# A change to a kernel

A Trainium2 kernel in Tile for eight cores. Each change is traced through the code before it is run; then its result is given, and at the end why.

## The inputs

From the reference program:

~~~python
kernel_name = 'mk_sandwich_d1_jaxref_r4_a4320f'
~~~

The reference program's inputs, by name, type and shape, before any split over the cores:

~~~text
L0_attn_x: bfloat16 [4, 1024, 256]
L0_attn_c_attn_w: bfloat16 [768, 256]
L0_attn_c_attn_b: bfloat16 [768]
L0_attn_q2l_w: bfloat16 [32, 16]
L0_attn_q2l_b: bfloat16 [32]
L0_attn_kv2l_w: bfloat16 [32, 16]
L0_attn_kv2l_b: bfloat16 [32]
L0_attn_l2o_w: bfloat16 [16, 32]
L0_attn_l2o_b: bfloat16 [16]
L0_attn_wqk_w: bfloat16 [32, 32]
L0_attn_wqk_b: bfloat16 [32]
L0_attn_cproj_w: bfloat16 [256, 256]
L0_attn_cproj_b: bfloat16 [256]
L0_ffn_w_qkv: bfloat16 [256, 768]
L0_ffn_w_o: bfloat16 [256, 256]
L0_ffn_g1: bfloat16 [256]
L0_ffn_b1: bfloat16 [256]
L0_ffn_wg: bfloat16 [256, 8]
L0_ffn_w1: bfloat16 [8, 256, 1024]
L0_ffn_bb1: bfloat16 [8, 1024]
L0_ffn_w2: bfloat16 [8, 1024, 256]
L0_ffn_bb2: bfloat16 [8, 256]
L0_ffn_g2: bfloat16 [256]
L0_ffn_b2: bfloat16 [256]
~~~

## The kernel

This version passes the check below.

~~~python
import contextlib
import ml_dtypes
import numpy as np
import concourse.bass as bass
from concourse import mybir
from concourse.kernels.custom_comms.operand import DstId, remote_transfer
from concourse.libnrt import PhysicalAddress, get_dma_mask_from_physical, logical_to_physical_core_id
BF = mybir.dt.bfloat16
F32 = mybir.dt.float32
ACT = mybir.ActivationFunctionType
ALU = mybir.AluOpType
AX = mybir.AxisListType
P = 128
NEG = -1.0e30
LIMIT = (60.0 * 4.0) ** 2
def input_shard_spec():
    return {"L0_attn_x": (("core_a", "core_b"), None, None)}
def _consts():
    bf = ml_dtypes.bfloat16
    cols, names, off = [], {}, 0
    def add(name, a):
        nonlocal off
        full = np.zeros((P, a.shape[1]), np.float32)
        full[: a.shape[0]] = a
        names[name] = (off, a.shape[0], a.shape[1])
        off += a.shape[1]
        cols.append(full)
    i = np.arange(P)
    add("ident", np.eye(P))
    add("i32rep", np.tile(np.eye(32), (1, 8)))
    isl = np.zeros((32, P))
    isl[:, 0:32] = np.eye(32)
    isl[:, 64:96] = np.eye(32)
    add("islot", isl)
    add("bm32", np.kron(np.eye(8), np.ones((16, 32))))
    for p in range(2):
        wm = np.zeros((P, P))
        ks = np.zeros((P, P))
        for s in range(2):
            h = 2 * p + s
            wm[32 * h : 32 * h + 32, 64 * s : 64 * s + 64] = 1.0
            ks[32 * h : 32 * h + 32, 64 * s : 64 * s + 32] = np.eye(32)
        add(f"wm{p}", wm)
        add(f"ks{p}", ks)
    ncrit = off
    mqk = np.where(i[None, :] <= i[:, None], 0.0, NEG)
    for j in range(2):
        a = np.zeros((P, P))
        m = np.zeros((P, P))
        for b in (0, 64):
            a[b : b + 64, 64 * j : 64 * j + 64] = np.eye(64)
            m[b : b + 64] = mqk[64 * j : 64 * j + 64]
        add(f"id64_{j}", a)
        add(f"mk64_{j}", m)
    for j in range(4):
        a = np.zeros((P, P))
        m = np.zeros((P, P))
        for b in range(0, P, 32):
            a[b : b + 32, 32 * j : 32 * j + 32] = np.eye(32)
            m[b : b + 32] = mqk[32 * j : 32 * j + 32]
        add(f"id32_{j}", a)
        add(f"mk32_{j}", m)
    add("ones", np.ones((P, P)))
    add("i16rep", np.tile(np.eye(16), (1, 8)))
    add("bm16", np.kron(np.eye(8), np.ones((16, 16))))
    add("hsel", (np.arange(P)[:, None] // 32 == np.arange(4)[None, :]) * (np.arange(P)[:, None] % 32 < 16) * 1.0)
    cb = np.concatenate(cols, 1).astype(bf)
    L, T = 32, 1024
    inv = (1.0 / 10000.0 ** (np.arange(0, L, 2, dtype=np.float32) / np.float32(L))).astype(np.float32)
    fr = np.outer(np.arange(T, dtype=np.float32), inv).astype(np.float32)
    cos = np.repeat(np.cos(fr), 2, -1).T
    sin = np.repeat(np.sin(fr), 2, -1).T
    rot = np.zeros((32, 32))
    for a in range(16):
        rot[2 * a, 2 * a + 1] = -1.0
        rot[2 * a + 1, 2 * a] = 1.0
    rotT = np.kron(np.eye(4), rot.T)
    kb = np.zeros((P, 1))
    kb[32] = kb[96] = 1.0
    c4, s4 = np.tile(cos, (4, 1)), np.tile(sin, (4, 1))
    cf = np.concatenate([rotT, kb, c4[:, :512], s4[:, :512], c4[:, 512:], s4[:, 512:]], 1).astype(np.float32)
    return cb, names, ncrit, cf
def _phys(logical, node):
    return logical_to_physical_core_id(logical, node, trn_type="TRN2")
def kernel(tc, ins, outs):
    nc = tc.nc
    out = outs[0]
    cb_np, cnames, ncrit, cf_np = _consts()
    cb_d = nc.inline_tensor(cb_np, name="const_bf")
    cf_d = nc.inline_tensor(cf_np, name="const_f32")
    pid = nc.partition_id()
    hh = pid % 2
    V, S, G, PE = nc.vector, nc.scalar, nc.gpsimd, nc.tensor
    mm = PE.matmul
    with contextlib.ExitStack() as st:
        cp = st.enter_context(tc.tile_pool(name="cp", bufs=1))
        wp = st.enter_context(tc.tile_pool(name="wp", bufs=2))
        ptp = st.enter_context(tc.tile_pool(name="ptp", bufs=2))
        ps_s = st.enter_context(tc.tile_pool(name="ps_s", bufs=3, space=bass.MemoryType.PSUM))
        ps_m = st.enter_context(tc.tile_pool(name="ps_m", bufs=1, space=bass.MemoryType.PSUM))
        ps_o = st.enter_context(tc.tile_pool(name="ps_o", bufs=1, space=bass.MemoryType.PSUM))
        def psm(shape, dt=F32, name="m"):
            return ps_m.tile(shape, dt, tag="m", name=name)
        def pss(shape, dt=F32, name="s"):
            return ps_s.tile(shape, dt, tag="s", name=name)
        psr = pss
        def load(shape, src, dt=BF, eng=None, name=None):
            t = cp.tile(shape, dt, name=name)
            (eng or nc.sync).dma_start(out=t[:], in_=src)
            return t
        col = lambda n: ins["L0_attn_" + n].rearrange("(n o) -> n o", o=1)
        xr = ins["L0_attn_x"][0].rearrange("(t p) c -> p t c", p=P)
        x_sb = cp.tile([P, 8, 256], BF, name="x_sb")
        nc.sync.dma_start(out=x_sb[:, 0:4, :], in_=xr[:, 0:4, :])
        q2l = load([32, 16], ins["L0_attn_q2l_w"][:, :], name="q2l", eng=nc.scalar)
        kv2l = load([32, 16], ins["L0_attn_kv2l_w"][:, :], name="kv2l", eng=nc.scalar)
        cb = cp.tile([P, cb_np.shape[1]], BF, name="cb")
        nc.scalar.dma_start(out=cb[:, 0:ncrit], in_=cb_d[:, 0:ncrit])
        C = {k: cb[0:r, o : o + n] for k, (o, r, n) in cnames.items()}
        caw = ins["L0_attn_c_attn_w"].rearrange("(j n) c -> n j c", j=3)
        wn = cp.tile([P, 3, 256], BF, name="wn")
        nc.sync.dma_start(out=wn[:], in_=caw[bass.ds(hh * 128, 128), :, :])
        wqk = load([32, 32], ins["L0_attn_wqk_w"][:, :], name="wqk", eng=nc.scalar)
        bqkv = cp.tile([P, 3], BF, name="bqkv")
        cab = ins["L0_attn_c_attn_b"].rearrange("(j n) -> n j", j=3)
        nc.scalar.dma_start(out=bqkv[:], in_=cab[bass.ds(hh * 128, 128), :])
        lb = cp.tile([32, 4], BF, name="lb")
        for j, n in enumerate(("q2l_b", "kv2l_b", "wqk_b")):
            nc.scalar.dma_start(out=lb[:, j : j + 1], in_=col(n))
        cf = cp.tile([P, cf_np.shape[1]], F32, tag="late", name="cf")
        nc.sync.dma_start(out=cf[:, 0:1153], in_=cf_d[:, 0:1153])
        l2o = load([16, 32], ins["L0_attn_l2o_w"][:, :], name="l2o", eng=nc.scalar)
        nc.scalar.dma_start(out=lb[0:16, 3:4], in_=col("l2o_b"))
        nc.sync.dma_start(out=cb[:, ncrit:], in_=cb_d[:, ncrit:])
        nc.sync.dma_start(out=x_sb[:, 4:8, :], in_=xr[:, 4:8, :])
        nc.sync.dma_start(out=cf[:, 1153:2177], in_=cf_d[:, 1153:2177])
        tabs = [(cf[:, 129:641], cf[:, 641:1153]), (cf[:, 1153:1665], cf[:, 1665:2177])]
        rotT, kb1 = cf[:, 0:128], cf[:, 128:129]
        cpw = cp.tile([P, 2, 2, 128], BF, name="cpw")
        cproj = ins["L0_attn_cproj_w"].rearrange("(o p) c -> p o c", p=P)
        nc.sync.dma_start(out=cpw[:, :, 0, :], in_=cproj[:, :, bass.ds(hh * 128, 128)])
        nc.sync.dma_start(out=cpw[:, :, 1, :], in_=cproj[:, :, bass.ds((1 - hh) * 128, 128)])
        row = lambda n: ins["L0_" + n].rearrange("(o n) -> o n", o=1).to_broadcast([P, 256])
        vecs = cp.tile([P, 5, 256], BF, name="vecs")
        nc.sync.dma_start(out=vecs[:, 4, :], in_=row("attn_cproj_b"))
        wqkv = ins["L0_ffn_w_qkv"].rearrange("(k p) (j n) -> p k j n", p=P, j=3)
        w2n = cp.tile([P, 2, 3, 128], BF, name="w2n")
        for k in range(2):
            nc.sync.dma_start(out=w2n[:, k], in_=wqkv[:, k, :, bass.ds(hh * 128, 128)])
        wo = cp.tile([P, 2, 256], BF, name="wo")
        nc.sync.dma_start(out=wo[:, 0, :], in_=ins["L0_ffn_w_o"][bass.ds(hh * 128, 128), :])
        nc.sync.dma_start(out=wo[:, 1, :], in_=ins["L0_ffn_w_o"][bass.ds((1 - hh) * 128, 128), :])
        for j, n in enumerate(("g1", "b1", "g2", "b2")):
            nc.sync.dma_start(out=vecs[:, j, :], in_=row("ffn_" + n))
        wg = load([P, 2, 8], ins["L0_ffn_wg"].rearrange("(k p) e -> p k e", p=P), name="wg")
        bb1n = load([64, 128], ins["L0_ffn_bb1"].rearrange("e (f p) -> (e f) p", p=P), name="bb1n")
        bb2 = load([8, 256], ins["L0_ffn_bb2"][:, :], name="bb2")
        w1 = cp.tile([P, 8, 2, 1024], BF, name="w1")
        w2 = cp.tile([P, 8, 8, 256], BF, name="w2")
        for e in range(8):
            nc.sync.dma_start(out=w1[:, e], in_=ins["L0_ffn_w1"][e].rearrange("(k p) f -> p k f", p=P))
            nc.sync.dma_start(out=w2[:, e], in_=ins["L0_ffn_w2"][e].rearrange("(k p) n -> p k n", p=P))
        nhalf = cp.tile([P, 8], F32, name="nhalf")
        G.memset(nhalf[:], -0.5)
        wqkT2 = cp.tile([32, 2, 64], BF, name="wqkT2")
        G.memset(wqkT2[:], 0.0)
        yo1 = [cp.tile([P, 512], BF, name=f"yo1_{c}") for c in range(2)]
        yo2 = [cp.tile([P, 256], BF, name=f"yo2_{c}") for c in range(2)]
        gath = nc.dram_tensor("gath", [2, 4, 512, 256], BF)
        tcc = st.enter_context(
            tc.collective(
                replica_groups=[list(range(8))],
                shared_outs=[t[:] for t in (*yo1, *yo2)] + [gath[:, :, :, :]],
                sems=6,
            )
        )
        sems = tcc.sems
        def arms(fn):
            for arm in tc.SwitchCoreId([mybir.EngineType.Pool], n=256):
                fn(arm, arm.logical % 8)
        def send(arm, rank_to, sem, src, dst):
            tgt = _phys(arm.logical - arm.logical % 8 + rank_to, arm.node_id_4)
            mask = get_dma_mask_from_physical(arm.pa.phys, tgt)
            pa = PhysicalAddress.from_phys(tgt)
            tcc.remote_dma_fused(
                [
                    remote_transfer(
                        dst_ids=[DstId(rid=pa.rid, pnc=pa.pnc)],
                        dma_engine_mask=mask,
                        remote_sem=sem.sem,
                        src=src,
                        dst=dst,
                    )
                ]
            )
            return bin(mask).count("1")
        def ln_stats(src_list):
            n = len(src_list)
            mv = wp.tile([P, 4, 2], F32, tag="mv", bufs=3, name="mv")
            rs = wp.tile([P, 4], F32, tag="rs", bufs=3, name="rs")
            for i, s in enumerate(src_list):
                bs = wp.tile([P, 6], F32, tag="bs", bufs=4, name="bs")
                V.bn_stats(out=bs[:], in_=s)
                V.bn_aggr(out=mv[:, i, :], in_=bs[:])
            G.tensor_scalar(out=rs[:, 0:n], in0=mv[:, 0:n, 1], scalar1=1e-5, scalar2=None, op0=ALU.add)
            G.tensor_tensor(out=rs[:, 0:n], in0=rs[:, 0:n], in1=nhalf[:, 0:n], op=ALU.pow)
            return mv, rs
        def norm(dst, src, mv, rs, i, eng=None):
            (eng or V).tensor_scalar(out=dst, in0=src, scalar1=mv[:, i, 0:1], scalar2=rs[:, i : i + 1], op0=ALU.subtract, op1=ALU.mult)
        def trans4(dst, srcs, ps=None):
            t = (ps or psr)([P, 512], BF)
            for i, s in enumerate(srcs):
                PE.transpose(t[:, i * 128 : i * 128 + 128], s, C["ident"])
            V.tensor_copy(out=dst, in_=t[:, 0 : 128 * len(srcs)])
        def transpose_to(dst, src, r, n):
            t = psr([P, P], BF)
            PE.transpose(t[0:n, 0:r], src, C["ident"][0:r, 0:r])
            V.tensor_copy(out=dst, in_=t[0:n, 0:r])
        def rep(src, r, n, k):
            t = cp.tile([r, k, n], BF, name=nc.make_name("rep", add_next_id=True))
            V.tensor_copy(out=t[:], in_=src.unsqueeze(1).to_broadcast([r, k, n]))
            return t
        def blk(lhs, rhs, mask, n, name):
            t = psr([P, 256])
            mm(t[:, 0:n], lhs, rhs, start=True, stop=True)
            o = cp.tile([P, n], BF, name=name)
            V.tensor_tensor(out=o[:], in0=t[:, 0:n], in1=mask, op=ALU.mult)
            return o
        def comb(j, b, n, name):
            o = cp.tile([P, 2, n], BF, name=name)
            r = cp.tile([P, 2, n], BF, name=name + "r") if n == 256 else None
            t = psr([P, 2, 256])
            for k in range(2):
                mm(t[:, k, 0:n], wn[:, j, k * 128 : k * 128 + 128], b[:], start=True, stop=True)
            V.tensor_copy(out=o[:], in_=t[:, :, 0:n])
            if r is not None:
                tv = t[:].rearrange("p k (a two) -> p (k a) two", two=2)
                rv = r[:].rearrange("p k (a two) -> p (k a) two", two=2)
                S.mul(out=rv[:, :, 0], in_=tv[:, :, 1], mul=-1.0)
                S.copy(out=rv[:, :, 1], in_=tv[:, :, 0])
            return o, r
        f2 = lambda t: t[:].rearrange("p a b -> p (a b)")
        rq = rep(q2l[:], 32, 16, 8)
        rk = rep(kv2l[:], 32, 16, 8)
        bq = blk(f2(rq), C["i32rep"], C["bm32"], 256, "bq")
        bk = blk(f2(rk), C["i32rep"], C["bm32"], 256, "bk")
        wqkT = cp.tile([32, 32], BF, name="wqkT")
        transpose_to(wqkT[:], wqk[:], 32, 32)
        V.tensor_copy(out=wqkT2[:, :, 0:32], in_=wqkT[:].unsqueeze(1).to_broadcast([32, 2, 32]))
        wqT, wqTr = comb(0, bq, 256, "wqT")
        wkT, wkTr = comb(1, bk, 256, "wkT")
        ba = cp.tile([P, 4], F32, name="ba")
        bb = cp.tile([P, 4], F32, name="bb")
        t = psr([P, 8])
        for qk, b in enumerate((bq, bk)):
            for m in range(2):
                j = 2 * qk + m
                mm(t[:, j : j + 1], b[:, m * 128 : m * 128 + 128], bqkv[:, qk : qk + 1], start=True, stop=False)
                mm(t[:, j : j + 1], C["i32rep"][:, 0:128], lb[:, qk : qk + 1], start=False, stop=True)
        V.tensor_copy(out=ba[:], in_=t[:, 0:4])
        t = psr([P, 8])
        mm(t[:, 0:4], rotT, ba[:], start=True, stop=True)
        V.tensor_copy(out=bb[:], in_=t[:, 0:4])
        wsp = [blk(C["i32rep"][:, 0:128], f2(wqkT2), C[f"wm{p}"], 128, f"wsp{p}") for p in range(2)]
        qb = cp.tile([P, 1], F32, name="qb")
        t = psr([P, 8])
        mm(t[:, 0:1], C["islot"], lb[:, 2:3], start=True, stop=True)
        V.tensor_copy(out=qb[:], in_=t[:, 0:1])
        qa1 = cp.tile([P, 4, 1024], BF, name="qa1")
        ka1 = cp.tile([P, 4, 1024], BF, name="ka1")
        va1 = cp.tile([P, 8, 8, 17], BF, name="va1")
        qa2 = cp.tile([P, 2, 1024], BF, name="qa2")
        ka2 = cp.tile([P, 2, 1024], BF, name="ka2")
        va2 = cp.tile([P, 8, 8, 17], BF, name="va2")
        xnTs = []
        def norm1(c):
            xn = wp.tile([P, 4, 256], BF, tag="xn", name="xn")
            for i2 in (0, 2):
                mv, rs = ln_stats([x_sb[:, 4 * c + i2 + i, :] for i in range(2)])
                for i in range(2):
                    norm(xn[:, i2 + i, :], x_sb[:, 4 * c + i2 + i, :], mv, rs, i)
            xnT = wp.tile([P, 2, 512], BF, tag="xT", name="xnT")
            for k in range(2):
                trans4(xnT[:, k, :], [xn[:, i, k * 128 : k * 128 + 128] for i in range(4)])
            xnTs.append(xnT)
        def qk1(c, m):
            cs = slice(c * 512, c * 512 + 512)
            xnT = xnTs[c]
            for qk, (wa, wb) in enumerate(((wqT, wqTr), (wkT, wkTr))):
                t = pss([P, 2, 512], name="pj")
                ts = []
                for r, (w, tab, bias) in enumerate(((wa, tabs[c][0], ba), (wb, tabs[c][1], bb))):
                    for k in range(2):
                        mm(t[:, r, :], w[:, k, m * 128 : m * 128 + 128], xnT[:, k, :], start=(k == 0), stop=(k == 1))
                    tt = wp.tile([P, 512], BF, tag="rt", bufs=3, name="rt")
                    j = 2 * qk + m
                    V.scalar_tensor_tensor(out=tt[:], in0=t[:, r, :], scalar=bias[:, j : j + 1], in1=tab, op0=ALU.add, op1=ALU.mult)
                    ts.append(tt)
                t = pss([P, 2, 512], name="pj2")
                for p in range(2):
                    w = wsp[p][:] if qk == 0 else C[f"ks{p}"]
                    mm(t[:, p, :], w, ts[0][:], start=True, stop=False)
                    mm(t[:, p, :], w, ts[1][:], start=False, stop=True)
                S.activation(out=(qa1 if qk == 0 else ka1)[:, 2 * m : 2 * m + 2, cs], in_=t[:], func=ACT.Identity, bias=(qb[:] if qk == 0 else kb1))
        def v1(c):
            t = psr([P, 4, 128], name="v1")
            for i in range(4):
                for k in range(2):
                    mm(t[:, i, :], xnTs[c][:, k, i * 128 : i * 128 + 128], wvT[:, k, :], start=(k == 0), stop=(k == 1))
            V.tensor_tensor(
                out=va1[:, 4 * c : 4 * c + 4, :, 0:16],
                in0=t[:].rearrange("p i (h d) -> p i h d", d=16),
                in1=bvb[:].rearrange("p (h d) -> p h d", d=16).unsqueeze(1).to_broadcast([P, 4, 8, 16]),
                op=ALU.add,
            )
        class Attn:
            def __init__(self, qa, ka, va, loc, kd, scale, rows, ids, mks, name):
                self.qa, self.ka, self.va, self.loc, self.kd, self.scale = qa, ka, va, loc, kd, scale
                self.rows, self.ids, self.mks, self.name = rows, ids, mks, name
                self.yr = {}
            def maxima(self, c, hg):
                cs = slice(c * 512, c * 512 + 512)
                qa, ka, kd = self.qa, self.ka, self.kd
                ng = c + 1
                mx = wp.tile([P, 4, 4, 2], F32, tag="mx", name="mx")
                for i in range(4):
                    qt = 4 * c + i
                    for g in range(ng):
                        n = min(512, (qt + 1) * 128 - 512 * g)
                        for h2 in range(0, 4, 2):
                            t = pss([P, 2, 512], name="sr")
                            pos = []
                            for e in range(2):
                                a, b = self.loc(4 * hg + h2 + e)
                                pos.append(b)
                                mm(t[:, e, 0:n], qa[b : b + kd, a, qt * 128 : qt * 128 + 128], ka[b : b + kd, a, g * 512 : g * 512 + n], start=True, stop=True, skip_group_check=True)
                            if g == c:
                                kk = P // len(self.ids)
                                for w, mk in zip(self.ids, self.mks):
                                    for e, b in enumerate(pos):
                                        mm(t[:, e, n - 128 : n], w[b : b + kk, :], mk[b : b + kk, :], start=False, stop=True, skip_group_check=True)
                            j = self.rows[1]
                            V.tensor_reduce(out=mx[:, i, j[h2] : j[h2 + 1] + 1 : j[h2 + 1] - j[h2], g], in_=t[:, :, 0:n], axis=AX.X, op=ALU.max)
                            yield
                nm = wp.tile([P, 4, 4], BF, tag="nm", name="nm")
                V.tensor_reduce(out=nm[:], in_=mx[:, :, :, 0:ng], axis=AX.X, op=ALU.max, negate=True)
                t = psm([4, 512], BF, name="nmT")
                for i in range(4):
                    PE.transpose(t[:, i * 128 : i * 128 + 128], nm[:, i, :], C["ident"])
                mr = wp.tile([4, 512], BF, tag="mr", name="mr")
                V.tensor_copy(out=mr[:], in_=t[:])
                for pr, a0, j0, n in self.rows[0](hg):
                    nc.sync.dma_start(out=qa[pr : pr + 1, a0 : a0 + n, cs], in_=mr[j0 : j0 + n, :])
            def probs(self, c, hg):
                qa, ka, va, kd = self.qa, self.ka, self.va, self.kd
                if hg == 0:
                    self.yr[c] = wp.tile([P, 4, 128], BF, tag="yr", name="yr")
                yr = self.yr[c]
                nf = 4 * c
                W = nf * 512 + 1280
                doff = [nf * 512 + o for o in (0, 512, 896, 1152)]
                po = ps_o.tile([P, 4, 4, 17], F32, tag="o", name="po")
                for h2 in range(0, 4, 2):
                    locs = [self.loc(4 * hg + h2 + e) for e in range(2)]
                    pt = ptp.tile([P, 2, 4 * 512 + 1280], BF, tag="pt", name="pt")
                    off = 0
                    groups = [[(kb, 0)] for kb in range(nf)] + [[(nf, 0)], [(nf + 1, 128)], [(nf + 2, 256), (nf + 3, 384)]]
                    for grp in groups:
                        t = pss([P, 2, 512], name="st")
                        w = 0
                        for kb, q0 in grp:
                            n = 512 - q0
                            for e, (a, b) in enumerate(locs):
                                mm(
                                    t[:, e, w : w + n],
                                    ka[b : b + kd + 1, a, kb * 128 : kb * 128 + 128],
                                    qa[b : b + kd + 1, a, c * 512 + q0 : c * 512 + 512],
                                    start=True,
                                    stop=True,
                                    skip_group_check=True,
                                )
                            w += n
                        S.activation(out=pt[:, :, off : off + w], in_=t[:, :, 0:w], func=ACT.Exp, scale=self.scale)
                        off += w
                        yield
                    for j in range(4):
                        d = pt[:, :, doff[j] : doff[j] + 128]
                        G.affine_select(out=d, in_=d, pattern=[[0, 2], [1, 128]], compare_op=ALU.is_ge, fill=0.0, base=0, channel_multiplier=-1)
                    for e in range(2):
                        for i in range(4):
                            for kb in range(nf + i + 1):
                                o = kb * 512 + i * 128 if kb < nf else doff[kb - nf] + (i - (kb - nf)) * 128
                                mm(po[:, i, h2 + e, :], pt[:, e, o : o + 128], va[:, kb, 4 * hg + h2 + e, :], start=(kb == 0), stop=(kb == nf + i))
                rc = wp.tile([P, 4, 4], F32, tag="rc", name="rc")
                V.reciprocal(out=rc[:], in_=po[:, :, :, 16])
                V.tensor_tensor(
                    out=yr[:, :, hg * 64 : hg * 64 + 64].rearrange("p i (h d) -> p i h d", d=16),
                    in0=po[:, :, :, 0:16],
                    in1=rc[:].unsqueeze(3).to_broadcast([P, 4, 4, 16]),
                    op=ALU.mult,
                )
        A1 = Attn(
            qa1, ka1, va1, lambda h: (h // 2, 64 * (h % 2)), 32, float(32.0**-0.5),
            (lambda hg: [(32, 2 * hg, 0, 2), (96, 2 * hg, 2, 2)], [0, 2, 1, 3]),
            [C["id64_0"], C["id64_1"]], [C["mk64_0"], C["mk64_1"]], "a1",
        )
        A2 = Attn(
            qa2, ka2, va2, lambda h: (h // 4, 32 * (h % 4)), 16, 0.25,
            (lambda hg: [(32 * g + 16, hg, g, 1) for g in range(4)], [0, 1, 2, 3]),
            [C[f"id32_{j}"] for j in range(4)], [C[f"mk32_{j}"] for j in range(4)], "a2",
        )
        x1o = cp.tile([P, 2, 2, 256], F32, name="x1o")
        late = {}
        squares = {}
        def mid(c):
            cs = slice(c * 512, c * 512 + 512)
            yr = A1.yr[c]
            yT = wp.tile([P, 512], BF, tag="yT", name="yT")
            trans4(yT[:], [yr[:, i, :] for i in range(4)], psm)
            cnt = []
            arms(lambda arm, r: cnt.append(send(arm, r ^ 1, sems[c], yT[:], yo1[c][:])))
            tcc.wait_inc(sems[c], cnt[0], acquire=[yo1[c][:]])
            x1 = wp.tile([P, 4, 256], F32, tag="x1", bufs=1, name="x1")
            for i2 in range(0, 4, 2):
                t = psm([P, 2, 256], name="z")
                for i in (i2, i2 + 1):
                    mm(t[:, i - i2, :], yT[:, i * 128 : i * 128 + 128], cpT[:, 0, :], start=True, stop=False)
                    mm(t[:, i - i2, :], yo1[c][:, i * 128 : i * 128 + 128], cpT[:, 1, :], start=False, stop=True)
                V.tensor_tensor(out=x1[:, i2 : i2 + 2, :], in0=t[:], in1=vecs[:, 4, :].unsqueeze(1).to_broadcast([P, 2, 256]), op=ALU.add)
            xb = wp.tile([P, 4, 256], BF, tag="xn", name="xb")
            for i2 in (0, 2):
                mv, rs = ln_stats([x1[:, i2 + i, :] for i in range(2)])
                for i in range(i2, i2 + 2):
                    norm(x1[:, i, :], x1[:, i, :], mv, rs, i - i2)
                    V.tensor_tensor(out=x1[:, i, :], in0=x1[:, i, :], in1=x_sb[:, 4 * c + i, :], op=ALU.add)
                mv, rs = ln_stats([x1[:, i2 + i, :] for i in range(2)])
                for i in range(i2, i2 + 2):
                    norm(xb[:, i, :], x1[:, i, :], mv, rs, i - i2)
            xT = wp.tile([P, 2, 512], BF, tag="xT", name="xT")
            for k in range(2):
                trans4(xT[:, k, :], [xb[:, i, k * 128 : k * 128 + 128] for i in range(4)], psm)
            sqs = []
            for j, dst in ((0, qa2), (1, ka2)):
                t = pss([P, 2, 512], name="q2")
                for m in range(2):
                    for k in range(2):
                        mm(t[:, m, :], w2s[:, k, j, 4 * m : 4 * m + 4, :].rearrange("p h d -> p (h d)"), xT[:, k, :], start=(k == 0), stop=(k == 1))
                sq = wp.tile([P, 2, 512], BF, tag="sq", name="sq")
                S.activation(out=sq[:], in_=t[:], func=ACT.Square)
                sqs.append(sq)
                if j:
                    V.tensor_scalar(out=dst[:, :, cs], in0=t[:], scalar1=kb2[:], scalar2=None, op0=ALU.add)
                else:
                    V.tensor_copy(out=dst[:, :, cs], in_=t[:])
            squares[c] = sqs
            t = psm([P, 4, 128], name="v2")
            for i in range(4):
                for k in range(2):
                    mm(t[:, i, :], xT[:, k, i * 128 : i * 128 + 128], w2n[:, k, 2, :], start=(k == 0), stop=(k == 1))
            V.tensor_copy(out=va2[:, 4 * c : 4 * c + 4, :, 0:16], in_=t[:].rearrange("p i (h d) -> p i h d", d=16))
            nc.sync.dma_start(out=x1o[:, c], in_=x1[:, bass.ds(hh * 2, 2), :])
            if c == 0:
                late["hs"] = cp.tile([P, 2, 2, 256], F32, tag="late", name="hs")
            mv, rs = ln_stats([x1o[:, c, i, :] for i in range(2)])
            for i in range(2):
                norm(late["hs"][:, c, i, :], x1o[:, c, i, :], mv, rs, i, eng=G)
        nrm = cp.tile([1, 3, 2], F32, name="nrm")
        flag = cp.tile([1, 2], mybir.dt.int32, name="flag")
        def bound(c):
            t = psm([P, 2, 4, 8], name="nq")
            for j, sq in enumerate(squares[c]):
                for i in range(4):
                    for m in range(2):
                        mm(t[:, j, i, 4 * m : 4 * m + 4], sq[:, m, i * 128 : i * 128 + 128], C["hsel"], start=True, stop=True)
            mx = wp.tile([P, 2], BF, tag="bmx", name="bmx")
            V.tensor_reduce(out=mx[:], in_=t[:].rearrange("p j i h -> p j (i h)"), axis=AX.X, op=ALU.max)
            t = psm([1, 2, 128], BF, name="nqT")
            for j in range(2):
                PE.transpose(t[:, j, :], mx[:, j : j + 1], C["ident"])
            V.tensor_reduce(out=nrm[:, c, :], in_=t[:], axis=AX.X, op=ALU.max)
            kx = nrm[:, c, 1:2]
            if c == 1:
                V.tensor_tensor(out=nrm[:, 2, 1:2], in0=nrm[:, 0, 1:2], in1=kx, op=ALU.max)
                kx = nrm[:, 2, 1:2]
            V.tensor_scalar(out=flag[:, c : c + 1], in0=nrm[:, c, 0:1], scalar1=kx, scalar2=LIMIT, op0=ALU.mult, op1=ALU.is_gt)
        def guard(c):
            v = nc.values_load(flag[0:1, c : c + 1], min_val=0, max_val=1)
            with tc.If(v > 0):
                run(A2.maxima(c, 0), A2.maxima(c, 1))
        hT = cp.tile([P, 2, 512], BF, name="hT")
        wt = cp.tile([P, 4, 8], F32, name="wt")
        def post(c):
            yr = A2.yr[c]
            hs = late["hs"]
            yT = wp.tile([P, 512], BF, tag="yT", name="yT")
            trans4(yT[:], [yr[:, i, :] for i in range(4)], psm)
            cnt = []
            def fn(arm, r):
                o = 256 * (1 - r % 2)
                cnt.append(send(arm, r ^ 1, sems[2 + c], yT[:, o : o + 256], yo2[c][:]))
            arms(fn)
            own = wp.tile([P, 256], BF, tag="own", name="own")
            nc.sync.dma_start(out=own[:], in_=yT[:, bass.ds(hh * 256, 256)])
            tcc.wait_inc(sems[2 + c], cnt[0], acquire=[yo2[c][:]])
            for i in range(2):
                t = psm([P, 512], name="o")
                mm(t[:, 0:256], own[:, i * 128 : i * 128 + 128], wo[:, 0, :], start=True, stop=False)
                mm(t[:, 0:256], yo2[c][:, i * 128 : i * 128 + 128], wo[:, 1, :], start=False, stop=True)
                V.tensor_tensor(out=hs[:, c, i, :], in0=t[:, 0:256], in1=hs[:, c, i, :], op=ALU.add)
            mv, rs = ln_stats([hs[:, c, i, :] for i in range(2)])
            for i in range(2):
                h = hs[:, c, i, :]
                norm(h, h, mv, rs, i)
                V.tensor_tensor(out=h, in0=h, in1=vecs[:, 0, :], op=ALU.mult)
                V.tensor_tensor(out=h, in0=h, in1=vecs[:, 1, :], op=ALU.add)
                hb = wp.tile([P, 2, 256], BF, tag="hb", name="hb")
                V.tensor_copy(out=hb[:, 0, :], in_=h)
                V.tensor_tensor(out=hb[:, 1, :], in0=h, in1=hb[:, 0, :], op=ALU.subtract)
                q = (2 * c + i) * 128
                t = psm([P, 2, 2, 128], BF)
                for a in range(2):
                    for k in range(2):
                        PE.transpose(t[:, a, k, :], hb[:, a, k * 128 : k * 128 + 128], C["ident"])
                V.tensor_copy(out=hT[:, :, q : q + 128], in_=t[:, 0])
                hl = wp.tile([P, 2, 128], BF, tag="hl", name="hl")
                V.tensor_copy(out=hl[:], in_=t[:, 1])
                t = psm([P, 8])
                for k in range(2):
                    mm(t[:], hT[:, k, q : q + 128], wg[:, k, :], start=(k == 0), stop=False)
                for k in range(2):
                    mm(t[:], hl[:, k, :], wg[:, k, :], start=False, stop=(k == 1))
                lg = wp.tile([P, 8], F32, tag="lg", name="lg")
                V.tensor_copy(out=lg[:], in_=t[:])
                m8 = wp.tile([P, 8], F32, tag="m8", name="m8")
                V.max(out=m8[:], in_=lg[:])
                nm1 = wp.tile([P, 1], F32, tag="nm1", name="nm1")
                V.tensor_scalar(out=nm1[:], in0=m8[:, 0:1], scalar1=m8[:, 1:2], scalar2=-0.5, op0=ALU.add, op1=ALU.mult)
                e = wp.tile([P, 8], F32, tag="e", name="e")
                S.activation(out=e[:], in_=lg[:], func=ACT.Tanh, bias=nm1[:])
                em = wp.tile([P, 8], F32, tag="em", name="em")
                V.tensor_scalar(out=em[:], in0=lg[:], scalar1=m8[:, 1:2], scalar2=0.5, op0=ALU.is_ge, op1=ALU.mult)
                w_ = wt[:, 2 * c + i, :]
                V.scalar_tensor_tensor(out=w_, in0=e[:], scalar=1.0, in1=em[:], op0=ALU.add, op1=ALU.mult)
                wb = wp.tile([P, 8], BF, tag="wb", name="wb")
                V.tensor_copy(out=wb[:], in_=w_)
                t = psm([8, P], BF)
                PE.transpose(t[:], wb[:], C["ident"])
                wT = wp.tile([8, P], BF, tag="wT", name="wT")
                V.tensor_copy(out=wT[:], in_=t[:])
                t = psm([P, 256])
                mm(t[:], wT[:], bb2[:], start=True, stop=True)
                V.tensor_tensor(out=h, in0=t[:], in1=h, op=ALU.add)
        def run(*gens):
            for g in gens:
                for _ in g:
                    pass
        def merge(a, b, na, nb):
            live = [(a, na), (b, nb)]
            while live:
                for g, n in list(live):
                    for _ in range(n):
                        if next(g, live) is live:
                            live.remove((g, n))
                            break
        def chain(*gens):
            for g in gens:
                yield from g
        def once(*fns):
            for fn in fns:
                fn()
                yield
        norm1(0)
        qk1(0, 0)
        run(A1.maxima(0, 0))
        qk1(0, 1)
        l2oT = cp.tile([32, 16], BF, name="l2oT")
        transpose_to(l2oT[:], l2o[:], 16, 32)
        rlo = rep(l2oT[:], 32, 16, 8)
        bv = blk(f2(rk), f2(rlo), C["bm16"], 128, "bv")
        wvT, _ = comb(2, bv, 128, "wvT")
        bvrow = cp.tile([1, 128], BF, name="bvrow")
        t = psr([P, P])
        mm(t[0:1, :], bqkv[:, 2:3], bv[:], start=True, stop=False)
        mm(t[0:1, :], lb[:, 1:2], f2(rlo), start=False, stop=False)
        mm(t[0:1, :], lb[0:16, 3:4], C["i16rep"], start=False, stop=True)
        V.tensor_copy(out=bvrow[:], in_=t[0:1, :])
        t = psr([P, P])
        mm(t[:], C["ones"][0:1, :], bvrow[:], start=True, stop=True)
        bvb = cp.tile([P, 128], F32, name="bvb")
        V.tensor_copy(out=bvb[:], in_=t[:])
        G.memset(va1[:, :, :, 16], 1.0)
        v1(0)
        norm1(1)
        merge(A1.maxima(0, 1), once(lambda: qk1(1, 0), lambda: qk1(1, 1), lambda: v1(1)), 2, 1)
        w2s = cp.tile([P, 2, 2, 8, 32], BF, name="w2s")
        G.memset(w2s[:], 0.0)
        G.memset(va2[:, :, :, 16], 1.0)
        for j in range(2):
            tc.keep_in_program_order(V.tensor_copy(out=w2s[:, :, j, :, 0:16], in_=w2n[:, :, j, :].rearrange("p k (h d) -> p k h d", d=16)))
        kb2 = cp.tile([P, 1], F32, name="kb2")
        kbi = cp.tile([P, 4], F32, name="kbi")
        G.iota(kbi[:], pattern=[[-32, 4]], base=-16, channel_multiplier=1, allow_small_or_imprecise_dtypes=True)
        V.tensor_scalar(out=kbi[:], in0=kbi[:], scalar1=0.0, scalar2=None, op0=ALU.is_equal)
        V.tensor_reduce(out=kb2[:], in_=kbi[:], axis=AX.X, op=ALU.add)
        cpT = cp.tile([P, 2, 256], BF, name="cpT")
        for k in range(2):
            trans4(cpT[:, k, :], [cpw[:, o, k, :] for o in range(2)])
        bb1 = cp.tile([P, 8, 8], BF, name="bb1")
        transpose_to(bb1[:].rearrange("p e f -> p (e f)"), bb1n[:], 64, 128)
        merge(A1.maxima(1, 0), chain(A1.probs(0, 0), A1.probs(0, 1)), 4, 3)
        with tc.high_priority():
            mid(0)
            bound(0)
        merge(A1.maxima(1, 1), A1.probs(1, 0), 1, 1)
        guard(0)
        merge(A1.probs(1, 1), chain(A2.probs(0, 0), A2.probs(0, 1)), 3, 1)
        with tc.high_priority():
            mid(1)
            bound(1)
        post(0)
        guard(1)
        res = cp.tile([P, 2, 2, 256], BF, name="res")
        def moe(c, experts):
            acc = late["hs"][:, c]
            for e in experts:
                h1 = wp.tile([P, 8, 256], BF, tag="h1", name="h1")
                for f2 in range(0, 8, 4):
                    t = pss([P, 4, 256], name="e1")
                    for f in range(4):
                        for k in range(2):
                            mm(t[:, f, :], w1[:, e, k, (f2 + f) * 128 : (f2 + f) * 128 + 128], hT[:, k, c * 256 : c * 256 + 256], start=(k == 0), stop=(k == 1))
                    for f in range(4):
                        S.activation(out=h1[:, f2 + f, :], in_=t[:, f, :], func=ACT.Gelu_apprx_tanh, bias=bb1[:, e, f2 + f : f2 + f + 1])
                te = pss([P, 2, 512], name="e2")
                for i in range(2):
                    t = te[:, i, 0:256]
                    for f in range(8):
                        mm(t, h1[:, f, i * 128 : i * 128 + 128], w2[:, e, f, :], start=(f == 0), stop=(f == 7))
                    V.scalar_tensor_tensor(out=acc[:, i, :], in0=t, scalar=wt[:, 2 * c + i, e : e + 1], in1=acc[:, i, :], op0=ALU.mult, op1=ALU.add)
        cnt = {}
        def tail(c):
            for i in range(2):
                a = late["hs"][:, c, i, :]
                mv, rs = ln_stats([a])
                norm(a, a, mv, rs, 0)
                V.tensor_tensor(out=a, in0=a, in1=vecs[:, 2, :], op=ALU.mult)
                V.tensor_tensor(out=a, in0=a, in1=vecs[:, 3, :], op=ALU.add)
                mv, rs = ln_stats([a])
                norm(a, a, mv, rs, 0)
                V.tensor_tensor(out=res[:, c, i, :], in0=a, in1=x1o[:, c, i, :], op=ALU.add)
            def fin(arm, r):
                dst = gath[c, r // 2, (r % 2) * 256 : (r % 2) * 256 + 256, :].rearrange("(t p) n -> p t n", p=P)
                cnt[r] = send(arm, 0, sems[4 + c], res[:, c], dst)
            arms(fin)
        def store(c):
            with tc.If(pid == 0):
                tcc.wait_inc(sems[4 + c], sum(cnt.values()), acquire=[gath[c]])
                for b in range(4):
                    nc.sync.dma_start(
                        out=out[b, c * 512 : c * 512 + 512, :].rearrange("(p x) n -> p (x n)", p=P),
                        in_=gath[c, b].rearrange("(p x) n -> p (x n)", p=P),
                    )
        with tc.manual_schedule(engines={mybir.EngineType.Activation}):
            run(A2.probs(1, 0), A2.probs(1, 1))
            moe(0, range(0, 4))
            with tc.high_priority():
                post(1)
            moe(0, range(4, 8))
            moe(1, range(8))
        tail(0)
        store(0)
        tail(1)
        store(1)
~~~

## The check

Each version is built for the chip and then run in the instruction-level simulator with its race detector on. The run must end, and the outputs must be finite and agree with the reference within bounds. A version can fail by a data race, a semaphore race, a deadlock, NaN or inf, wrong values, a read of memory that it has not written, or a refusal by the build. The simulator fills memory that was never written with NaN and refuses most reads of bytes that still belong to an earlier tile. Tile gives a tile its slot at its first write; tiles of one tag take their slots in the order in which the code first writes them, while other ready work may be reordered; a deadlock over slots is found when the kernel is built.

## Change 1, to the kernel above

~~~diff
--- before.py
+++ after.py
@@ -96,8 +96,8 @@
         cp = st.enter_context(tc.tile_pool(name="cp", bufs=1))
         wp = st.enter_context(tc.tile_pool(name="wp", bufs=2))
         ptp = st.enter_context(tc.tile_pool(name="ptp", bufs=2))
-        ps_s = st.enter_context(tc.tile_pool(name="ps_s", bufs=3, space=bass.MemoryType.PSUM))
-        ps_m = st.enter_context(tc.tile_pool(name="ps_m", bufs=1, space=bass.MemoryType.PSUM))
+        ps_s = st.enter_context(tc.tile_pool(name="ps_s", bufs=5, space=bass.MemoryType.PSUM))
+        ps_m = st.enter_context(tc.tile_pool(name="ps_m", bufs=2, space=bass.MemoryType.PSUM))
         ps_o = st.enter_context(tc.tile_pool(name="ps_o", bufs=1, space=bass.MemoryType.PSUM))
         def psm(shape, dt=F32, name="m"):
             return ps_m.tile(shape, dt, tag="m", name=name)
@@ -287,21 +287,21 @@
             cs = slice(c * 512, c * 512 + 512)
             xnT = xnTs[c]
             for qk, (wa, wb) in enumerate(((wqT, wqTr), (wkT, wkTr))):
-                t = pss([P, 2, 512], name="pj")
                 ts = []
-                for r, (w, tab, bias) in enumerate(((wa, tabs[c][0], ba), (wb, tabs[c][1], bb))):
+                for w, tab, bias in ((wa, tabs[c][0], ba), (wb, tabs[c][1], bb)):
+                    t = pss([P, 512], name="pj")
                     for k in range(2):
-                        mm(t[:, r, :], w[:, k, m * 128 : m * 128 + 128], xnT[:, k, :], start=(k == 0), stop=(k == 1))
+                        mm(t[:], w[:, k, m * 128 : m * 128 + 128], xnT[:, k, :], start=(k == 0), stop=(k == 1))
                     tt = wp.tile([P, 512], BF, tag="rt", bufs=3, name="rt")
                     j = 2 * qk + m
-                    V.scalar_tensor_tensor(out=tt[:], in0=t[:, r, :], scalar=bias[:, j : j + 1], in1=tab, op0=ALU.add, op1=ALU.mult)
+                    V.scalar_tensor_tensor(out=tt[:], in0=t[:], scalar=bias[:, j : j + 1], in1=tab, op0=ALU.add, op1=ALU.mult)
                     ts.append(tt)
-                t = pss([P, 2, 512], name="pj2")
                 for p in range(2):
                     w = wsp[p][:] if qk == 0 else C[f"ks{p}"]
-                    mm(t[:, p, :], w, ts[0][:], start=True, stop=False)
-                    mm(t[:, p, :], w, ts[1][:], start=False, stop=True)
-                S.activation(out=(qa1 if qk == 0 else ka1)[:, 2 * m : 2 * m + 2, cs], in_=t[:], func=ACT.Identity, bias=(qb[:] if qk == 0 else kb1))
+                    t = pss([P, 512], name="pj2")
+                    mm(t[:], w, ts[0][:], start=True, stop=False)
+                    mm(t[:], w, ts[1][:], start=False, stop=True)
+                    S.activation(out=(qa1 if qk == 0 else ka1)[:, 2 * m + p, cs], in_=t[:], func=ACT.Identity, bias=(qb[:] if qk == 0 else kb1))
         def v1(c):
             t = psr([P, 4, 128], name="v1")
             for i in range(4):
@@ -328,23 +328,23 @@
                     for g in range(ng):
                         n = min(512, (qt + 1) * 128 - 512 * g)
                         for h2 in range(0, 4, 2):
-                            t = pss([P, 2, 512], name="sr")
-                            pos = []
-                            for e in range(2):
-                                a, b = self.loc(4 * hg + h2 + e)
-                                pos.append(b)
-                                mm(t[:, e, 0:n], qa[b : b + kd, a, qt * 128 : qt * 128 + 128], ka[b : b + kd, a, g * 512 : g * 512 + n], start=True, stop=True, skip_group_check=True)
+                            tl = []
+                            for h in (h2, h2 + 1):
+                                a, b = self.loc(4 * hg + h)
+                                t = pss([P, 512], name="sr")
+                                tl.append((h, b, t))
+                                mm(t[:, 0:n], qa[b : b + kd, a, qt * 128 : qt * 128 + 128], ka[b : b + kd, a, g * 512 : g * 512 + n], start=True, stop=True, skip_group_check=True)
                             if g == c:
                                 kk = P // len(self.ids)
                                 for w, mk in zip(self.ids, self.mks):
-                                    for e, b in enumerate(pos):
-                                        mm(t[:, e, n - 128 : n], w[b : b + kk, :], mk[b : b + kk, :], start=False, stop=True, skip_group_check=True)
-                            j = self.rows[1]
-                            V.tensor_reduce(out=mx[:, i, j[h2] : j[h2 + 1] + 1 : j[h2 + 1] - j[h2], g], in_=t[:, :, 0:n], axis=AX.X, op=ALU.max)
+                                    for h, b, t in tl:
+                                        mm(t[:, n - 128 : n], w[b : b + kk, :], mk[b : b + kk, :], start=False, stop=True, skip_group_check=True)
+                            for h, b, t in tl:
+                                V.tensor_reduce(out=mx[:, i, self.rows[1][h], g : g + 1], in_=t[:, 0:n], axis=AX.X, op=ALU.max)
                             yield
                 nm = wp.tile([P, 4, 4], BF, tag="nm", name="nm")
                 V.tensor_reduce(out=nm[:], in_=mx[:, :, :, 0:ng], axis=AX.X, op=ALU.max, negate=True)
-                t = psm([4, 512], BF, name="nmT")
+                t = pss([4, 512], BF, name="nmT")
                 for i in range(4):
                     PE.transpose(t[:, i * 128 : i * 128 + 128], nm[:, i, :], C["ident"])
                 mr = wp.tile([4, 512], BF, tag="mr", name="mr")
@@ -366,13 +366,13 @@
                     off = 0
                     groups = [[(kb, 0)] for kb in range(nf)] + [[(nf, 0)], [(nf + 1, 128)], [(nf + 2, 256), (nf + 3, 384)]]
                     for grp in groups:
-                        t = pss([P, 2, 512], name="st")
+                        ts = [pss([P, 512], name="st") for _ in range(2)]
                         w = 0
                         for kb, q0 in grp:
                             n = 512 - q0
-                            for e, (a, b) in enumerate(locs):
+                            for t, (a, b) in zip(ts, locs):
                                 mm(
-                                    t[:, e, w : w + n],
+                                    t[:, w : w + n],
                                     ka[b : b + kd + 1, a, kb * 128 : kb * 128 + 128],
                                     qa[b : b + kd + 1, a, c * 512 + q0 : c * 512 + 512],
                                     start=True,
@@ -380,7 +380,8 @@
                                     skip_group_check=True,
                                 )
                             w += n
-                        S.activation(out=pt[:, :, off : off + w], in_=t[:, :, 0:w], func=ACT.Exp, scale=self.scale)
+                        for e, t in enumerate(ts):
+                            S.activation(out=pt[:, e, off : off + w], in_=t[:, 0:w], func=ACT.Exp, scale=self.scale)
                         off += w
                         yield
                     for j in range(4):
@@ -441,17 +442,17 @@
                 trans4(xT[:, k, :], [xb[:, i, k * 128 : k * 128 + 128] for i in range(4)], psm)
             sqs = []
             for j, dst in ((0, qa2), (1, ka2)):
-                t = pss([P, 2, 512], name="q2")
+                sq = wp.tile([P, 2, 512], BF, tag="sq", name="sq")
+                sqs.append(sq)
                 for m in range(2):
+                    t = psm([P, 512], name="q2")
                     for k in range(2):
-                        mm(t[:, m, :], w2s[:, k, j, 4 * m : 4 * m + 4, :].rearrange("p h d -> p (h d)"), xT[:, k, :], start=(k == 0), stop=(k == 1))
-                sq = wp.tile([P, 2, 512], BF, tag="sq", name="sq")
-                S.activation(out=sq[:], in_=t[:], func=ACT.Square)
-                sqs.append(sq)
-                if j:
-                    V.tensor_scalar(out=dst[:, :, cs], in0=t[:], scalar1=kb2[:], scalar2=None, op0=ALU.add)
-                else:
-                    V.tensor_copy(out=dst[:, :, cs], in_=t[:])
+                        mm(t[:], w2s[:, k, j, 4 * m : 4 * m + 4, :].rearrange("p h d -> p (h d)"), xT[:, k, :], start=(k == 0), stop=(k == 1))
+                    if j:
+                        V.tensor_scalar(out=dst[:, m, cs], in0=t[:], scalar1=kb2[:], scalar2=None, op0=ALU.add)
+                    else:
+                        V.tensor_copy(out=dst[:, m, cs], in_=t[:])
+                    S.activation(out=sq[:, m, :], in_=t[:], func=ACT.Square)
             squares[c] = sqs
             t = psm([P, 4, 128], name="v2")
             for i in range(4):
@@ -608,32 +609,30 @@
         bb1 = cp.tile([P, 8, 8], BF, name="bb1")
         transpose_to(bb1[:].rearrange("p e f -> p (e f)"), bb1n[:], 64, 128)
         merge(A1.maxima(1, 0), chain(A1.probs(0, 0), A1.probs(0, 1)), 4, 3)
-        with tc.high_priority():
-            mid(0)
-            bound(0)
+        mid(0)
+        bound(0)
         merge(A1.maxima(1, 1), A1.probs(1, 0), 1, 1)
         guard(0)
-        merge(A1.probs(1, 1), chain(A2.probs(0, 0), A2.probs(0, 1)), 3, 1)
-        with tc.high_priority():
-            mid(1)
-            bound(1)
-        post(0)
+        run(A1.probs(1, 1))
+        mid(1)
+        bound(1)
+        run(A2.probs(0, 0), A2.probs(0, 1))
         guard(1)
         res = cp.tile([P, 2, 2, 256], BF, name="res")
         def moe(c, experts):
             acc = late["hs"][:, c]
             for e in experts:
                 h1 = wp.tile([P, 8, 256], BF, tag="h1", name="h1")
-                for f2 in range(0, 8, 4):
-                    t = pss([P, 4, 256], name="e1")
-                    for f in range(4):
+                for f2 in range(0, 8, 2):
+                    t = pss([P, 2, 256], name="e1")
+                    for f in range(2):
                         for k in range(2):
                             mm(t[:, f, :], w1[:, e, k, (f2 + f) * 128 : (f2 + f) * 128 + 128], hT[:, k, c * 256 : c * 256 + 256], start=(k == 0), stop=(k == 1))
-                    for f in range(4):
+                    for f in range(2):
                         S.activation(out=h1[:, f2 + f, :], in_=t[:, f, :], func=ACT.Gelu_apprx_tanh, bias=bb1[:, e, f2 + f : f2 + f + 1])
-                te = pss([P, 2, 512], name="e2")
+                te = pss([P, 2, 256], name="e2")
                 for i in range(2):
-                    t = te[:, i, 0:256]
+                    t = te[:, i, :]
                     for f in range(8):
                         mm(t, h1[:, f, i * 128 : i * 128 + 128], w2[:, e, f, :], start=(f == 0), stop=(f == 7))
                     V.scalar_tensor_tensor(out=acc[:, i, :], in0=t, scalar=wt[:, 2 * c + i, e : e + 1], in1=acc[:, i, :], op0=ALU.mult, op1=ALU.add)
@@ -661,10 +660,13 @@
                         in_=gath[c, b].rearrange("(p x) n -> p (x n)", p=P),
                     )
         with tc.manual_schedule(engines={mybir.EngineType.Activation}):
-            run(A2.probs(1, 0), A2.probs(1, 1))
+            g = chain(A2.probs(1, 0), A2.probs(1, 1))
+            for _ in range(10):
+                next(g)
+            post(0)
+            run(g)
             moe(0, range(0, 4))
-            with tc.high_priority():
-                post(1)
+            post(1)
             moe(0, range(4, 8))
             moe(1, range(8))
         tail(0)
~~~

### Trace

1. Hunks in order.
 - Pools: `ps_s` goes from 3 to 5 bufs and `ps_m` from 1 to 2; `ps_o` stays at 1.
 - `qk1`: the `[P, 2, 512]` tiles `pj` and `pj2` become `[P, 512]` tiles, and the Identity activation runs once per `p`.
 - `maxima`: one `[P, 512]` tile per head, one reduce per head into `mx[:, i, self.rows[1][h], g : g + 1]`; `nmT` moves to tag "s".
 - `probs`: two tiles `ts` and two Exp activations per group.
 - `mid`: `q2` moves to tag "m", one tile per `m`; `sq` is filled in halves.
 - Driver: `high_priority` is dropped, the merge of `A1.probs(1, 1)` with `A2.probs(0, ·)` becomes sequential, and `post(0)` moves past `guard(1)`.
 - `moe`: `e1` halves to `[P, 2, 256]`, `e2` becomes `[P, 2, 256]`.
 - Manual block: ten `next(g)` calls, then `post(0)`, `run(g)`, and `post(1)` without priority.

2. PSUM space. Old "s" slots were 2*512*4 = 4096 B, two banks, so 3*2+1+1 = 8. New "s" slots must be one bank. The largest remaining "s" tiles are `comb`'s `psr([P, 2, 256])` = 2048 B, `v1`'s `[P, 4, 128]` = 2048 B, `e1` and `e2` = 2048 B, and `[P, 512]` F32 = 2048 B. Tag "m": `z`, `q2` and `v2` are 2048 B each. `po` is 4*4*17*4 = 1088 B. Banks: 5+2+1 = 8, exactly the 16 KiB per partition. Had any "s" tile kept `[P, 2, 512]`, the build would fail; `pj`, `pj2`, `sr`, `st`, `q2` and `e2` are all converted, and `e1` is halved.

3. `qk1`. With m=0, qk=0, two `pj` tiles each take a two-matmul group; `V.scalar_tensor_tensor` drains each into `rt`. Tag `rt` has 3 slots and two are live at once. `pj2` for p=0 takes `wsp[0]` with `ts[0]`, then `ts[1]` accumulating, and the output goes to `qa1[:, 0, cs]`; p=1 goes to index 1. For m=1 the indices are 2 and 3. The old slice `2 * m : 2 * m + 2` covered the same places. Bias `[P, 1]` is unchanged. Shapes agree.

4. `maxima`, head mapping. Old code gave e=0 the place `j[h2]` and e=1 the place `j[h2+1]`. New code uses `self.rows[1][h]` with h in 0..3, so A1 maps 0,1,2,3 to 0,2,1,3 as before. Does `h` carry the group offset by mistake? `self.loc(4 * hg + h)` adds it only there, so index 4 never occurs.

5. `maxima`, accumulation. Trip c=0, i=0: n=128; head 0 at b=0 writes its own bank with `start=True`, head 1 at b=64 another. The mask matmuls with `start=False` add to columns n-128..n, whose bits the first matmul set. Does any other `start=True` hit that bank between? The next tile written is another slot, and the reduce must finish before reuse. The Trainium skill says writes of different row tiles into one bank are not safe together; heads at different `b` have separate tiles, so that stays kept apart. At c=1, g=0 has n=512 and no mask; g=1, i=3 has n=512 with the mask on the last 128. All `mx` entries with g < ng are written before the negated reduce reads `0:ng`.

6. `nmT` is `[4, 512]` BF16 in an "s" slot, four transposes of `[128, 4]`, each an even unit-step run of 128, then one copy to `mr`. No "s" tile is held across a `yield` in `maxima` or `probs`, so 5 slots against at most two jointly written tiles cannot starve.

7. `probs`. For nf=4 the groups have widths 512 (five times), 384, and 256+128=384. `off` ends at 5*512+768 = 3328, which equals `4 * 512 + 1280`. Each Exp writes `pt[:, e, off : off + w]` from `t[:, 0:w]`, and both e are written. In the last group the second matmul's `start=True` clears bits for the first's columns, but neither accumulates further. First writes go `ts[0]` then `ts[1]`, in creation order.

8. `mid`. `q2` for j=0, m=0 writes one bank, VectorE copies to `dst[:, m, cs]`, ScalarE squares into `sq[:, m, :]`. Do VectorE and ScalarE collide on reading one bank? Two engines on the same bank within a tensor are serialized by the dependency tracker, so the two reads get an order. `kb2[:]` is still a `[P, 1]` F32 scalar. Both halves of `sq` are written before `bound` reads `sq[:, m, ...]`. Tag `sq` has 2 slots; mid(1)'s first waits for bound(0)'s matmuls, earlier in the code. Tag "m" never holds more than one needed tile at once here.

9. Driver order. `A2.probs(0, ·)` reads chunk 0 of `qa2`, written by mid(0) and possibly guard(0), both earlier. mid(1) now precedes it but writes columns 512..1023 only. `guard(1)` loads `flag[0:1, 1:2]`, written by `bound(1)` earlier, and its maxima touch columns 512 and up before `A2.probs(1, ·)`.

10. Tag `yr`, 2 slots. First writes: A1.yr[0], A1.yr[1], A2.yr[0], A2.yr[1]. A2.yr[0] needs A1.yr[0] released, which mid(0)'s transposes do. A2.yr[1] needs A1.yr[1] released by mid(1), now well before. No later write is needed for either release. Tag `x1` has one slot; mid(0)'s readers all precede mid(1).

11. Manual block. `A2.probs(1, 0)` yields 7 per `h2`, 14 in all, 28 for the chain, so ten `next` calls do not exhaust it. At the tenth, `h2`=0 is complete with its `po` columns, and three groups of `h2`=2 are in the second `pt` slot. Then `post(0)` puts two Tanh on the fixed ScalarE order. Does Tanh depend on a later ScalarE instruction? Its input `lg` comes from `hT`, `hl`, `wg`, `hs[:, 0]`, `own` and `yo2[0]`, all resting on A2.yr[0], finished before. It uses tag "m" only; the held `po` slot and `pt` slots are not requested. The fixed order has no cycle.

12. Does moe(0) read unset data? `hT` columns 0..255 and `wt[:, 0:2, :]` come from `post(0)`, which precedes `moe(0, range(0, 4))`. `moe(1)` follows post(1). `hs[:, 1]` is set by mid(1), before post(1).

13. Semaphores. Each `sems[2 + c]` still has one send per core and one wait, to its own buffer `yo2[c]`. Both cores of a pair send before waiting in code order, and only the position of `post(0)` moved. Unprinted `wait_inc` internals are not decided here; `post(1)` with the same send and wait already sat in that block.

14. `moe`. `f2` runs 0,2,4,6 with f 0..1, so `h1[:, 0..7]` and `bb1` 0..7 are covered. `e2` places two 256-column groups in one bank; group i=0 is stopped before i=1's `start=True` clears its bits, and cleared bits leave data. VectorE's read of half 0 against the PE write of half 1 is a same-bank pair, which the tracker serializes.

15. Weighing. Bank count is exact but fits, all indices cover the old ranges, and slot orders are free of cycles. The riskiest place is `post(0)` amid a live `po` and the fixed ScalarE order; it closes because its PSUM tiles come from `psm` and its Tanh rests on no later ScalarE instruction. The forecast is a pass.

Verdict before the run: it passes the check (chance of passing: 87 in 100).

### Result

The version passed the check.

## Why change 1 passed

A near version deadlocked:

~~~text
concourse.bass_interp.DeadlockException: Deadlock detected!
Tile po_2114 (needed by I-2235, InstMatmult from kernel.py::394) is waiting for a slot of tag 'o' of pool 'ps_o' (bufs=1); all of that tag's slots are held by po_2099.
Tile pt_2255 (needed by I-2260, InstActivation from kernel.py::384) is waiting for a slot of tag 'pt' (without tag= or offset=, a tile's tag is its name) of pool 'ptp' (bufs=2); all of that tag's slots are held by pt_2115, pt_2224.
Tile st_2293 (needed by I-2295, InstMatmult from kernel.py::374) is waiting for a slot of tag 's' of pool 'ps_s' (bufs=5); all of that tag's slots are held by st_2256, st_2257, st_2274, st_2275, st_2292.
[cut]
~~~

From that version to this one:

~~~diff
--- before.py
+++ after.py
@@ -614,7 +614,8 @@
         merge(A1.maxima(1, 1), A1.probs(1, 0), 1, 1)
         guard(0)
-        merge(A1.probs(1, 1), chain(A2.probs(0, 0), A2.probs(0, 1)), 2, 1)
+        run(A1.probs(1, 1))
         mid(1)
         bound(1)
+        run(A2.probs(0, 0), A2.probs(0, 1))
         guard(1)
         res = cp.tile([P, 2, 2, 256], BF, name="res")
~~~

The likeliest place to break was the single `ps_o` slot. One `probs` call keeps its `po` from the first PV matmul until the reciprocal and multiply after both `h2` halves.

`run(A1.probs(1, 1))`, then `mid(1)` and `bound(1)`, then `run(A2.probs(0, 0), A2.probs(0, 1))` leaves only one `probs` generator live at a time. Each `po`, with its `pt`, is therefore released by work written before the next one is needed. `post(0)`, placed inside the manual block's half-finished generator, takes PSUM only through `psm`.

The near version merged the two at 2:1. In round 4, A1's eighth call writes `po_2099`, and A2's fourth call needs `po_2114`. A1's second half holds `pt_2224` and A2's unfinished half holds `pt_2115`, so `pt_2255` waits. By id order, with 18 ids to a 2:1 round, `st_2256`, `st_2257`, `st_2274`, `st_2275` and `st_2292` are A2's score tiles, undrained because their Exps need `pt_2255`. They fill all five "s" slots, and `st_2293` waits.

A1 still has its calls 13 and 14, two groups, written later. They can get no slot, so `po_2099` is never freed. The deciding rule, that tiles of one tag are first written in code order, is stated under "The check"; the message shows the cycle.

On a chip. No chip run of this version is shown, and a pass in the simulator leaves that open.

The trace in hindsight. The forecast was right. Steps 2 and 11 carried most of it, but no step tested the removed merge against the one `po` slot; step 9 covers the reorder only through the data read.

Step 6 is false: "5 slots against at most two jointly written tiles cannot starve". With the same tiles and bufs=5, the near run held all five. What prevents it here is the sequential driver.

Step 9 is false: "its maxima touch columns 512 and up". At g=0 `maxima(1, ...)` reads `ka` columns 0 to 511; only its `qa` reads and writes are confined to 512 and up.

Step 11 is false read literally: "It uses tag "m" only". `post` also takes `wp` tags such as "yT" and "own"; its PSUM is "m" only. Its "all resting on A2.yr[0]" is too wide as well: `wg` is a loaded weight, `hs[:, 0]` is first filled by `mid(0)`, and `yo2[0]` comes from the peer core.

The pass settles the semaphore doubt of step 13 for the simulator.

To carry over. When generators that each hold a tile across yields are merged or unmerged, count calls to see whether a second one needs a single-buffered tag before the first has issued its releasing work, and whether its waiting tiles can fill a tag the first still needs.
